# Spectral synthesis, normalised attention, and a feed-forward stage on selected rows

A Trainium2 kernel in raw Bass, and a series of changes to it. Each change is traced through the code, then its result is given.

Three stages run one after the other, each as one program per engine with semaphores as the only order between engines. Stage 1 scales spectral coefficients on the vector engine, multiplies them on the tensor engine into PSUM and stores `spec`. Stage 2 pipelines 64 blocks through numbered slots, partly unrolled in Python and partly in a register loop of four slots per trip, and writes `out` and the records `recs`. Stage 3 takes 1024 records per step into `rt`, builds `feat`, runs six layers through the five `ps_main` banks, and scatters `oc` to the rows named in `dest`. In stage 3 `rec_used` orders record reloads and scatters, `pe_layer`, `act_relu`, `dve_relu` and `dve_relo` order the layers, and `oc_free` orders the reuse of `oc`.

## The inputs

The reference program's inputs, by name, type and shape:

~~~text
x: float32 [64, 256, 257, 2]
L0_tok_sqrt_eig: float32 [1, 256, 257]
L0_tok_pct: float32 [257, 256, 256]
L0_attn_K: float32 [512, 512]
L0_attn_temperature: float32 [1]
L0_attn_bias: float32 [1]
L0_ffn_W: float32 [7, 160, 160]
L0_ffn_b: float32 [7, 160]
~~~

## The kernel

This version passes the check below. Parts that the changes do not touch are left out, as marked.

~~~python
from contextlib import ExitStack
import numpy as np
import concourse.bass as bass
from concourse import mybir
F32 = mybir.dt.float32
F32R = mybir.dt.float32r
U32 = mybir.dt.uint32
ACT = mybir.ActivationFunctionType
ALU = mybir.AluOpType
AX_X = mybir.AxisListType.X
P = 128
NB, NLAT, MMAX, NLON = 64, 256, 257, 512
TILES = NLAT // P
CH = NLON // P
EPS = 1e-5
GM = 8
GROUPS = (MMAX - 1) // GM
RING1 = 4
ROW = 40
OUT_LO, OUT_W = 128, 32
FAR = 1048576.0
HALF = NLON // 2
MID = 5
WCOLS = 3 * P + 224
TJ = 8
MAGIC = 12582912.0
def wait(eng, sem, value):
    if isinstance(value, int) and value <= 0:
        return
    eng.wait_ge(sem, value)
def stage1_spectrum(nc, ctx0, xs_in, pct_in, se_in, spec, recs):
    with ExitStack() as ctx:
        def sb(name, shape, dt=F32):
            return ctx.enter_context(nc.sbuf_tensor(name, shape, dt))
        def sem(name):
            return ctx.enter_context(nc.semaphore(name))
# ... lines 37 to 40 left out
        stage = sb("stage", [P, 2, GM, NLAT])
        rec0 = sb("rec0", [P, 32, ROW])
        bank = [ctx.enter_context(nc.psum_tensor(f"s1b{i}", [P, 2, NLAT], F32)) for i in range(8)]
        se_loaded = sem("se_loaded")
# ... lines 45 to 52 left out
        @block.sync
        def _(sp):
            def load(g, b):
                sp.dma_start(xg[:, b], xs_in[:, bass.ds(g * GM * 2, GM * 2), :]).then_inc(loaded[b], 16)
                sp.dma_start(pg[:, b], pct_in[:, bass.ds(g * GM * 2, GM * 2), :]).then_inc(loaded[b], 16)
            sp.dma_start(se[:, :], se_in).then_inc(se_loaded, 16)
            for b in range(RING1):
                load(b, b)
            with nc.sync.Fori(RING1, GROUPS - RING1 + 1, RING1) as g0:
                for b in range(RING1):
                    sp.wait_ge(summed, g0 + (b - RING1 + 1))
                    load(g0 + b, b)
            sp.wait_ge(summed, GROUPS - RING1 + 1)
            sp.dma_start(xg[:, 0, 0:2], xs_in[:, GROUPS * GM * 2:, :]).then_inc(loaded[0], 16)
            sp.dma_start(pg[:, 0, 0:2], pct_in[:, GROUPS * GM * 2:, :]).then_inc(loaded[0], 16)
        @block.vector
        def _(dve):
            def scale(g, b):
                wait(dve, summed, g - 1)
                nc.vector.tensor_tensor(
                    cg[:, b % 2], xg[:, b], se_view(g), ALU.mult).then_inc(scaled, 1)
            def se_view(g):
                v = se[:, bass.ds(g * GM * 2, GM * 2)]
                return v.unsqueeze(2).to_broadcast([P, GM * 2, P])
            nc.vector.memset(rec0[:, :, 1:ROW], 0.0).then_inc(rec_filled, 1)
            nc.vector.memset(rec0[:, :, 0:1], FAR).then_inc(rec_filled, 1)
            dve.wait_ge(se_loaded, 16)
            for b in range(RING1):
                dve.wait_ge(loaded[b], 32)
                scale(b, b)
            with nc.vector.Fori(RING1, GROUPS - RING1 + 1, RING1) as g0:
                for b in range(RING1):
                    dve.wait_ge(loaded[b], g0 * (32 // RING1) + 32)
                    scale(g0 + b, b)
            dve.wait_ge(loaded[0], 32 * (GROUPS // RING1 + 1))
            dve.wait_ge(summed, GROUPS - 1)
            nc.vector.tensor_tensor(
                cg[:, 0, 0:2], xg[:, 0, 0:2],
                se[:, GROUPS * GM * 2:].unsqueeze(2).to_broadcast([P, 2, P]), ALU.mult).then_inc(scaled, 1)
        @block.tensor
        def _(pe):
            def multiply(g, b):
                pe.wait_ge(scaled, g + 1)
                wait(pe, copied, (g - 1) * 4)
                for m in range(GM):
                    for h in range(2):
                        last = nc.tensor.matmul(bank[(b % 2) * 4 + m // 2][:, m % 2, :],
                                                cg[:, b % 2, m * 2 + h, :], pg[:, b, m * 2 + h, :],
                                                start=(h == 0), stop=(h == 1))
                last.then_inc(summed, 1)
            for b in range(RING1):
                multiply(b, b)
            with nc.tensor.Fori(RING1, GROUPS - RING1 + 1, RING1) as g0:
                for b in range(RING1):
                    multiply(g0 + b, b)
            pe.wait_ge(scaled, GROUPS + 1)
            pe.wait_ge(copied, (GROUPS - 1) * 4)
            for h in range(2):
                last = nc.tensor.matmul(bank[0][:, 0, :], cg[:, 0, h, :], pg[:, 0, h, :],
                                        start=(h == 0), stop=(h == 1))
            last.then_inc(summed, 1)
        @block.scalar
        def _(act):
            def copy_out(g, b):
                act.wait_ge(summed, g + 1)
                if isinstance(g, int):
                    wait(act, stored[b % 2], 32 * (g // 2))
                else:
                    act.wait_ge(stored[b % 2], g * 16 - 16 * (b % 2))
                for j in range(4):
                    nc.scalar.copy(stage[:, b % 2, 2 * j:2 * j + 2, :],
                                   bank[(b % 2) * 4 + j][:, :, :]).then_inc(copied, 1)
                act.wait_ge(copied, g * 4 + 4)
                for c in range(2):
                    act.dma_start(spec[:, bass.ds(g * GM + c * NLAT, GM), :],
                                  stage[c * NB:(c + 1) * NB, b % 2]).then_inc(stored[b % 2], 16)
            for b in range(RING1):
                copy_out(b, b)
            with nc.scalar.Fori(RING1, GROUPS - RING1 + 1, RING1) as g0:
                for b in range(RING1):
                    copy_out(g0 + b, b)
            act.wait_ge(summed, GROUPS + 1)
            act.wait_ge(stored[0], 32 * (GROUPS // 2))
            nc.scalar.copy(stage[:, 0, 0, :], bank[0][:, 0, :]).then_inc(copied, 1)
            act.wait_ge(copied, GROUPS * 4 + 1)
            act.dma_start(spec[:, NLAT, :], stage[0:NB, 0, 0, :]).then_inc(stored[0], 16)
            act.wait_ge(stored[0], 32 * (GROUPS // 2) + 16)
            act.wait_ge(stored[1], 32 * (GROUPS // 2))
        @block.gpsimd
        def _(pool):
            pool.wait_ge(rec_filled, 2)
            view = recs.rearrange("(p q r) w -> p q r w", p=P, r=32)
            for q in range(4):
                pool.dma_start(view[:, q], rec0[:, :, :]).then_inc(rec_stored, 16)
            pool.wait_ge(rec_stored, 64)
def stage2_blocks(nc, ctx0, K_in, temp_in, bias_in, dft_in, band_in, weight16_in, row_in, tri_in, ident_in,
                  spec, recs, out, count_i):
    with ExitStack() as ctx:
        def sb(name, shape, dt=F32):
            return ctx.enter_context(nc.sbuf_tensor(name, shape, dt))
        def sem(name):
            return ctx.enter_context(nc.semaphore(name))
# ... lines 155 to 185 left out
        v4 = sb("v4", [P, 2, TILES * 4])
        rec = sb("rec", [P, 4, TILES, ROW])
        bn1 = sb("bn1", [P, TILES, 6])
        bn2 = sb("bn2", [P, TILES, 6])
# ... lines 190 to 208 left out
        ps_dft = [ctx.enter_context(nc.psum_tensor(f"ps_dft{i}", [P, NLON], F32)) for i in range(2)]
        ps_kx = [ctx.enter_context(nc.psum_tensor(f"ps_kx{i}", [P, NLON], F32)) for i in range(2)]
        ps_av = [ctx.enter_context(nc.psum_tensor(f"ps_av{i}", [P, NLON], F32)) for i in range(2)]
        ps_l = ctx.enter_context(nc.psum_tensor("ps_l", [P, TILES, NLAT], F32))
        ps_pT = ctx.enter_context(nc.psum_tensor("ps_pT", [P, TILES, NLAT], F32))
# ... lines 214 to 249 left out
        dve_wb = sem("dve_wb")
        dve_v4 = sem("dve_v4")
        pool_l = sem("pool_l")
        pool_nmx = sem("pool_nmx")
        pool_ve = sem("pool_ve")
        pool_rstd1 = sem("pool_rstd1")
        pool_rstd2 = sem("pool_rstd2")
        pool_sc2 = sem("pool_sc2")
        pool_above = sem("pool_above")
        pool_mask = sem("pool_mask")
        pool_idx = sem("pool_idx")
        pool_rec = sem("pool_rec")
        rec_sent = [sem(f"rec_sent{i}") for i in range(4)]
        cnt_stored = sem("cnt_stored")
        block = ctx.enter_context(nc.Block())
        CONSTS = 11
        FIRST, LAST = -2, NB + 2
        LOOP = (7, NB - 5)
        def settled(eng):
            eng.nop(nofuse=True)
        def slots(eng, slot):
            for i in range(FIRST, LOOP[0]):
                slot(i, i % 4, lambda n: 0 <= n < NB)
            with eng.Fori(LOOP[0], LOOP[1] - 3, 4) as i0:
                for u in range(4):
                    slot(i0 + u, (LOOP[0] + u) % 4, lambda n: True)
            for i in range(LOOP[1], LAST + 1):
                slot(i, i % 4, lambda n: 0 <= n < NB)
        @block.sync
        def _(sp):
            for dst, src in ((dft[:, :, :], dft_in), (Kf[:, :, :], K_in), (band[:, :, :], band_in),
                             (w16[:, :], weight16_in), (tri[:, :], tri_in), (ident[:, :], ident_in),
                             (temp[:, :], temp_in.to_broadcast([P, 1])), (bias[:, :], bias_in.to_broadcast([P, 1])),
                             (rows[:, :], row_in)):
                sp.dma_start(dst, src).then_inc(const_loaded, 16)
            def load(n, k):
                sp.dma_start(xt[:, k].rearrange("p (h q) w -> p h (q w)", h=2),
                             spec[n].rearrange("(h p q) w -> p h (q w)", h=2, q=2)).then_inc(x_loaded[k], 16)
            for n in range(4):
                load(n, n)
            def slot(i, k, has):
                if has(i + 6):
                    sp.wait_ge(pe_dft, (i + 2) * 2 + 2)
                    load(i + 6, (k + 2) % 4)
                if has(i - 2):
                    sp.wait_ge(act_out, (i - 2) * 2 + 2)
                    sp.dma_start(out[i - 2].rearrange("(t p) w -> p t w", p=P),
                                 o[:, k % 2]).then_inc(out_stored[k % 2], 16)
            for i in range(FIRST, LOOP[0]):
                slot(i, i % 4, lambda n: 0 <= n < NB)
            with nc.sync.Fori(LOOP[0], LOOP[1] - 7, 4) as i0:
                for u in range(4):
                    slot(i0 + u, (LOOP[0] + u) % 4, lambda n: True)
            for i in range(LOOP[1] - 4, LAST + 1):
                slot(i, i % 4, lambda n: 0 <= n < NB)
            sp.wait_ge(out_stored[0], 16 * NB // 2)
            sp.wait_ge(out_stored[1], 16 * NB // 2)
        @block.tensor
        def _(pe):
            def product3(out_ap, pairs):
                n = len(pairs)
                for j, (whi, wlo, mhi, mlo) in enumerate(pairs):
                    nc.tensor.matmul(out_ap, whi, mhi, start=(j == 0), stop=False)
                    nc.tensor.matmul(out_ap, whi, mlo, start=False, stop=False)
                    last = nc.tensor.matmul(out_ap, wlo, mhi, start=False, stop=(j == n - 1))
                return last
            def keys(i, k):
                pe.wait_ge(dve_xTlo, i * 2 + 2)
                pe.wait_ge(act_xThi, i * 2 + 2)
                for b in range(2):
                    for e in (2 * b, 2 * b + 1):
                        last = product3(ps_kx[b][:, (e % 2) * NLAT:(e % 2 + 1) * NLAT],
                                        [(Khi[:, d, e * P:(e + 1) * P], Klo[:, d, e * P:(e + 1) * P],
                                          xThi[:, k % 2, d, :], xTlo[:, k % 2, d, :]) for d in range(CH)])
                    last.then_inc(pe_key, 1)
            def probs_T(n):
                pe.wait_ge(act_exp, n * 2 + 2)
                wait(pe, dve_pTlo, n)
                for t in range(TILES):
                    for s in range(TILES):
                        last = nc.tensor.transpose(ps_pT[:, s, t * P:(t + 1) * P],
                                                   pr[:, t, s * P:(s + 1) * P], ident[:, :])
                last.then_inc(pe_pT, 1)
            def inverse_dft(n, k):
                pe.wait_ge(x_loaded[k], n * 4 + (16 - 4 * k))
                for t in range(TILES):
                    wait(pe, dve_h, (n - 1) * 4 + 2 * t + 2)
                    for q in range(2):
                        for c in range(2):
                            last = nc.tensor.matmul(ps_dft[t][:, q * HALF:(q + 1) * HALF],
                                                    xt[:, k, c * 2 + q, t * P:(t + 1) * P],
                                                    dft[:, c * 2 + q, :], start=(c == 0), stop=(c == 1))
                    last.then_inc(pe_dft, 1)
            def attend(n, k):
                pe.wait_ge(act_pThi, n + 1)
                pe.wait_ge(dve_pTlo, n + 1)
                pe.wait_ge(act_xnhi, n + 1)
                pe.wait_ge(dve_xnlo, n + 1)
                for t in range(TILES):
                    wait(pe, dve_h2, (n - 1) * 2 + t + 1)
                    product3(ps_av[t][:, :],
                             [(pThi[:, s, t * P:(t + 1) * P], pTlo[:, s, t * P:(t + 1) * P],
                               xnhi[:, k, s, :], xnlo[:, k, s, :]) for s in range(TILES)]).then_inc(pe_av, 1)
            def rank(n, k):
                pe.wait_ge(pool_mask, n * 4 + 4)
                pe.wait_ge(act_tanh, n + 2 if not isinstance(n, int) else min(n + 2, NB))
                nc.tensor.matmul(ps_l[:, 0, 0:3], tri[:, :], mask3[:, k % 2, :], start=True, stop=False)
                nc.tensor.matmul(ps_l[:, 0, 0:3], ones[:, :], acc3[:, k % 2, :],
                                 start=False, stop=True).then_inc(pe_rank, 1)
            def x_T(n, k):
                pe.wait_ge(dve_xn, n * 2 + 2)
                wait(pe, dve_keylo, n * 2)
                wait(pe, act_keyhi, n * 2)
                for t in range(TILES):
                    for d in range(CH):
                        last = nc.tensor.transpose(ps_kx[t][:, d * P:(d + 1) * P],
                                                   xn[:, k % 2, t, d * P:(d + 1) * P], ident[:, :])
                    last.then_inc(pe_xT, 1)
            def logits(i, k):
                pe.wait_ge(dve_keylo, i * 2 + 2)
                pe.wait_ge(act_keyhi, i * 2 + 2)
                wait(pe, act_tanh, i)
                wait(pe, act_pos, i - 1)
                for t in range(TILES):
                    last = product3(ps_l[:, t, :],
                                    [(keyhi[:, e, t * P:(t + 1) * P], keylo[:, e, t * P:(t + 1) * P],
                                      xThi[:, k % 2, e, :], xTlo[:, k % 2, e, :]) for e in range(CH)])
                last.then_inc(pe_logit, 1)
# ... lines 378 to 461 left out
        def _(dve):
# ... lines 463 to 568 left out
            slots(nc.vector, slot)
        @block.gpsimd
        def _(pool):
            def slot(i, k, has):
                if has(i - 1):
                    pool.wait_ge(act_tanh, i)
                    wait(pool, act_exp, (i - 1) * 2)
                    nc.gpsimd.tensor_tensor(lg[:, :, :], th[:, :, :], band[:, :, :], ALU.add).then_inc(pool_l, 1)
                    pool.wait_ge(dve_max, i * 2)
                    settled(pool)
                    nc.gpsimd.tensor_scalar(nmx[:, :], mx[:, :], -1.0, None, ALU.mult).then_inc(pool_nmx, 1)
                if has(i - 2):
                    n, r2 = i - 2, k % 2
                    pool.wait_ge(dve_mv2, n * 2 + 2)
                    settled(pool)
                    nc.gpsimd.tensor_scalar(ve[:, 1, :], mv2[:, r2, :, 1], EPS, None, ALU.add).then_inc(pool_ve, 1)
                    pool.wait_ge(pool_ve, n + 1 + (min(n + 4, NB) if isinstance(n, int) else n + 4))
                    nc.gpsimd.tensor_tensor(rstd2[:, r2, :], ve[:, 1, :], mhalf[:, :], ALU.pow).then_inc(pool_rstd2, 1)
                    pool.wait_ge(pool_rstd2, n + 1)
                    wait(pool, act_out, (n - 1) * 2)
                    settled(pool)
                    nc.gpsimd.tensor_scalar(sc2[:, r2, :], rstd2[:, r2, :], 1.0, None, ALU.add).then_inc(pool_sc2, 1)
                    for t in range(TILES):
                        nc.gpsimd.tensor_scalar(sh2[:, r2, t:t + 1], mv2[:, r2, t, 0:1], rstd2[:, r2, t:t + 1], -1.0,
                                                ALU.mult, ALU.mult).then_inc(pool_sc2, 1)
                if has(i - 3):
# ... lines 595 to 601 left out
                    settled(pool)
                    nc.gpsimd.tensor_scalar(nom[:, :], mask3[:, r2, 0:2], -FAR, FAR, ALU.mult,
                                            ALU.add).then_inc(pool_idx, 1)
                    pool.wait_ge(pool_idx, n * 3 + 1)
                    nc.gpsimd.tensor_tensor(fidx[:, :], pos[:, r2, 0:2], nom[:, :], ALU.add).then_inc(pool_idx, 1)
                    pool.wait_ge(pool_idx, n * 3 + 2)
                    settled(pool)
                    nc.gpsimd.tensor_copy(idx[:, r4, :], fidx[:, :]).then_inc(pool_idx, 1)
                    nc.gpsimd.tensor_copy(rec[:, r4, :, 0], rows[:, :]).then_inc(pool_rec, 1)
                    nc.gpsimd.tensor_copy(rec[:, r4, :, 1:5],
                                          v4[:, r2, :].rearrange("p (t g) -> p t g", t=TILES)).then_inc(pool_rec, 1)
                    nc.gpsimd.tensor_copy(rec[:, r4, :, 5], x2[:, r2, :, 29]).then_inc(pool_rec, 1)
                    pool.wait_ge(act_out, n * 2 + 2)
                    settled(pool)
                    nc.gpsimd.tensor_copy(rec[:, r4, :, 8:ROW],
                                          o[:, r2, :, OUT_LO:OUT_LO + OUT_W]).then_inc(pool_rec, 1)
                    pool.wait_ge(pool_rec, n * 4 + 4)
                    pool.wait_ge(pool_idx, n * 3 + 3)
                    settled(pool)
                    nc.gpsimd.tensor_scalar(rows[:, :], rows[:, :], float(NLAT * 16), None, ALU.add)
                    for t in range(TILES):
                        nc.gpsimd.indirect_dma_start(
                            out=recs[:, :], out_offset=bass.IndirectOffsetOnAxis(ap=idx[:, r4, t:t + 1], axis=0),
                            in_=rec[:, r4, t, :], in_offset=None, bounds_check=NB * NLAT - 1,
                            oob_is_err=False).then_inc(rec_sent[r4], 16)
                if has(i - 2):
                    n, r2 = i - 2, k % 2
                    pool.wait_ge(dve_x2, n * 2 + 2)
                    settled(pool)
                    nc.gpsimd.tensor_scalar(above[:, :, :], x2[:, r2, :, 0:2], 0.5, None, ALU.is_ge).then_inc(pool_above, 1)
                    pool.wait_ge(pool_above, n + 1)
                    nc.gpsimd.tensor_tensor(mask3[:, r2, 0:2], above[:, :, 0], above[:, :, 1], ALU.mult).then_inc(pool_mask, 1)
                    nc.gpsimd.tensor_copy(acc3[:, r2, 0:1], acc3[:, 1 - r2, 2:3]).then_inc(pool_mask, 1)
                    pool.wait_ge(pool_mask, n * 4 + 2)
                    nc.gpsimd.tensor_tensor(acc3[:, r2, 1:2], acc3[:, r2, 0:1], mask3[:, r2, 0:1],
                                            ALU.add).then_inc(pool_mask, 1)
                    pool.wait_ge(pool_mask, n * 4 + 3)
                    nc.gpsimd.tensor_tensor(acc3[:, r2, 2:3], acc3[:, r2, 1:2], mask3[:, r2, 1:2],
                                            ALU.add).then_inc(pool_mask, 1)
                    if not isinstance(n, int) or n + 1 < NB:
                        pool.wait_ge(pool_mask, n * 4 + 4)
                if has(i + 2):
                    n, r4 = i + 2, (k + 2) % 4
                    pool.wait_ge(dve_mv1, n * 2 + 2)
                    settled(pool)
                    nc.gpsimd.tensor_scalar(ve[:, 0, :], mv1[:, r4, :, 1], EPS, None, ALU.add).then_inc(pool_ve, 1)
                    pool.wait_ge(pool_ve, (max(n - 3, 0) if isinstance(n, int) else n - 3) + n + 1)
                    wait(pool, dve_xn, (n - 3) * 2)
                    nc.gpsimd.tensor_tensor(rstd1[:, r4, :], ve[:, 0, :], mhalf[:, :], ALU.pow).then_inc(pool_rstd1, 1)
            pool.wait_ge(const_loaded, 16 * 9)
            pool.wait_ge(consts_set, 5)
            slots(nc.gpsimd, slot)
            for r in range(4):
                pool.wait_ge(rec_sent[r], 32 * (NB // 4))
            nc.gpsimd.tensor_copy(count_i[:, :], pos[:, (NB - 1) % 2, 2:3])
def stage3_ffn(nc, W1_in, Wm_in, W7_in, bias_in, sel_in, iota_in, ident_in, recs, out, count_i):
    with ExitStack() as ctx:
        def sb(name, shape, dt=F32):
            return ctx.enter_context(nc.sbuf_tensor(name, shape, dt))
        def sem(name):
            return ctx.enter_context(nc.semaphore(name))
        W1f = sb("W1f", [64, 6, P])
        W1h = sb("W1h", [64, 6, P], F32R)
        W1l = sb("W1l", [64, 6, P])
        W1 = sb("W1", [64, 6, P], F32R)
        Wf = sb("Wf", [P, MID, WCOLS])
        Whi = sb("Whi", [P, MID, WCOLS], F32R)
        Wlo = sb("Wlo", [P, MID, WCOLS], F32R)
        W7 = sb("W7", [P, 5])
        fb = sb("fb", [P, 13])
        sel = sb("sel", [64, 2])
        iota = sb("iota", [P, 16])
        ident = sb("ident3", [P, P])
        rt = sb("rt", [P, 1, TJ, ROW])
        n16 = sb("n16", [P, TJ, 4])
        oph = sb("oph", [P, TJ], F32R)
        feat = sb("feat", [P, TJ, 64])
        xin = sb("xin", [64, TJ * P], F32R)
        act_f = sb("act_f", [P, 2, 5, 512])
        act_hi = sb("act_hi", [P, 2, 5, 512], F32R)
        act_lo = sb("act_lo", [P, 2, 5, 512], F32R)
        res = sb("res", [P, 4, 2 * TJ])
        hot = sb("hot", [P, 2 * TJ, 16])
        oc = sb("oc", [P, TJ, OUT_W])
        dest = sb("dest", [P, TJ], U32)
        ps_main = [ctx.enter_context(nc.psum_tensor(f"ps_main{i}", [P, 512], F32)) for i in range(5)]
        ps_x = [ctx.enter_context(nc.psum_tensor(f"ps_x{i}", [P, 512], F32)) for i in range(2)]
        ps_y = ctx.enter_context(nc.psum_tensor("ps_y", [P, 2 * TJ], F32))
        w_loaded = sem("w_loaded")
        w_hi = sem("w_hi")
        w_lo = sem("w_lo")
        w1_lo = sem("w1_lo")
        feat_zero = sem("feat_zero")
        rec_loaded = sem("rec_loaded")
        rec_used = sem("rec_used")
        oc_free = sem("oc_free")
        feat_part = sem("feat_part")
        feat_made = sem("feat_made")
        feat_T = sem("feat_T")
        xin_made = sem("xin_made")
        pe_layer = sem("pe_layer")
        act_relu = sem("act_relu")
        dve_relu = sem("dve_relu")
        dve_relo = sem("dve_relo")
        pe_y = sem("pe_y")
        dve_res = sem("dve_res")
        dve_hot = sem("dve_hot")
        scattered = sem("scattered")
        block = ctx.enter_context(nc.Block())
        LAYERS = MID + 1
        order = (0, 1, 2, 3, 4)
        def steps(eng, body):
            count = eng.value_load(count_i[0:1, 0:1], min_val=0, max_val=NB * NLAT)
            with eng.Fori(0, NB * NLAT // (TJ * P)) as s:
                with eng.If(count > s * (TJ * P)):
                    body(s)
        @block.sync
        def _(sp):
            for dst, src in ((W1f[:, :, :], W1_in), (Wf[:, :, :], Wm_in), (W7[:, :], W7_in), (fb[:, :], bias_in),
                             (sel[:, :], sel_in), (iota[:, :], iota_in), (ident[:, :], ident_in)):
                sp.dma_start(dst, src).then_inc(w_loaded, 16)
            def body(s):
                sp.wait_ge(rec_used, s + 1)
                sp.dma_start(rt[:, 0], recs[bass.ds(s * (TJ * P), TJ * P), :]
                             .rearrange("(p j) w -> p j w", p=P)).then_inc(rec_loaded, 16)
            steps(nc.sync, body)
        @block.vector
        def _(dve):
            nc.vector.memset(feat[:, :, :], 0.0).then_inc(feat_zero, 1)
            nc.vector.memset(rt[:, 0], 0.0).then_inc(rec_used, 1)
            dve.wait_ge(w_loaded, 16 * 7)
            dve.wait_ge(w_hi, 2)
            nc.vector.tensor_tensor(Wlo[:, :, :], Wf[:, :, :], Whi[:, :, :].bitcast(F32), ALU.subtract).then_inc(w_lo, 1)
            nc.vector.tensor_tensor(W1l[:, :, :], W1f[:, :, :], W1h[:, :, :].bitcast(F32), ALU.subtract).then_inc(w1_lo, 1)
            dve.wait_ge(w1_lo, 1)
            nc.vector.tensor_scalar(W1l[:, :, :], W1l[:, :, :], sel[:, 1:2], None, ALU.mult).then_inc(w1_lo, 1)
            dve.wait_ge(w1_lo, 2)
            nc.vector.scalar_tensor_tensor(
                out=W1[:, :, :].rearrange("p a b -> p (a b)"), in0=W1h[:, :, :].bitcast(F32).rearrange("p a b -> p (a b)"),
                scalar=sel[:, 0:1], in1=W1l[:, :, :].rearrange("p a b -> p (a b)"), op0=ALU.mult, op1=ALU.add).then_inc(w_lo, 1)
            dve.wait_ge(feat_zero, 1)
            def body(s):
                r = rt[:, 0]
                v = r[:, :, 1:5]
                dve.wait_ge(rec_loaded, s * 16 + 16)
                nc.vector.tensor_scalar(n16[:, :, :], v, 0.0, 16.0, ALU.is_gt, ALU.mult).then_inc(feat_part, 1)
                nc.vector.tensor_copy(oph[:, :], r[:, :, 5]).then_inc(feat_part, 1)
                dve.wait_ge(feat_part, s * 2 + 2)
                f4 = feat[:, :, :].rearrange("p j (q w) -> p j q w", q=2)
                for at in (0, 4):
                    nc.vector.tensor_tensor(f4[:, :, :, at:at + 2], n16[:, :, :].rearrange("p j (b q) -> p j q b", q=2),
                                            v.rearrange("p j (b q) -> p j q b", q=2), ALU.subtract).then_inc(feat_made, 1)
                high = oph[:, :].bitcast(F32).unsqueeze(2).to_broadcast([P, TJ, 2])
                for at in (2, 6):
                    nc.vector.tensor_copy(f4[:, :, :, at], high).then_inc(feat_made, 1)
                nc.vector.tensor_tensor(f4[:, :, :, 3], r[:, :, 5].unsqueeze(2).to_broadcast([P, TJ, 2]), high,
                                        ALU.subtract).then_inc(feat_made, 1)
                for L in range(LAYERS):
                    for i, g in enumerate(order):
                        done = s * (5 * LAYERS) + (5 * L + i + 1)
                        dve.wait_ge(pe_layer, done)
                        if L < LAYERS - 1:
                            dve.wait_ge(act_relu, s * (5 * MID) + (5 * L + i + 1))
                        col = (L if g < 4 else 6 + L)
                        nc.vector.tensor_scalar(act_f[:, L % 2, g], ps_main[g][:, :], fb[:, col:col + 1], 0.0,
                                                ALU.add, ALU.max).then_inc(dve_relu, 1)
                        if L < LAYERS - 1:
                            dve.wait_ge(dve_relu, done)
                            nc.vector.tensor_tensor(act_lo[:, L % 2, g], act_f[:, L % 2, g],
                                                    act_hi[:, L % 2, g].bitcast(F32), ALU.subtract).then_inc(dve_relo, 1)
                dve.wait_ge(pe_y, s + 1)
                nc.vector.tensor_scalar(res[:, 0], ps_y[:, :], fb[:, 12:13], -1.0, ALU.add, ALU.max).then_inc(dve_res, 1)
                dve.wait_ge(dve_res, s * 4 + 1)
                nc.vector.tensor_scalar(res[:, 1], res[:, 0], 16.0, MAGIC, ALU.min, ALU.add).then_inc(dve_res, 1)
                dve.wait_ge(dve_res, s * 4 + 2)
                nc.vector.tensor_scalar(res[:, 2], res[:, 1], -MAGIC, 0.0, ALU.add, ALU.max).then_inc(dve_res, 1)
                dve.wait_ge(dve_res, s * 4 + 3)
                nc.vector.tensor_scalar(res[:, 3], res[:, 2], 15.0, None, ALU.min).then_inc(dve_res, 1)
                dve.wait_ge(dve_res, s * 4 + 4)
                nc.vector.tensor_tensor(hot[:, :, :], iota[:, :].unsqueeze(1).to_broadcast([P, 2 * TJ, 16]),
                                        res[:, 3].unsqueeze(2).to_broadcast([P, 2 * TJ, 16]), ALU.is_equal).then_inc(dve_hot, 1)
                dve.wait_ge(dve_hot, s + 1)
                dve.wait_ge(oc_free, s + 1)
                for q in range(2):
                    nc.vector.scalar_tensor_tensor(out=oc[:, :, q * 16:(q + 1) * 16], in0=hot[:, q * TJ:(q + 1) * TJ],
                                                   scalar=2.0, in1=r[:, :, 8 + q * 16:24 + q * 16],
                                                   op0=ALU.mult, op1=ALU.add)
                nc.vector.tensor_copy(dest[:, :], r[:, :, 0]).then_inc(rec_used, 1)
            steps(nc.vector, body)
        @block.scalar
        def _(act):
            act.wait_ge(w_loaded, 16 * 7)
            nc.scalar.copy(Whi[:, :, :], Wf[:, :, :]).then_inc(w_hi, 1)
            nc.scalar.copy(W1h[:, :, :], W1f[:, :, :]).then_inc(w_hi, 1)
            def body(s):
                act.wait_ge(feat_T, s + 1)
                for a in range(2):
                    nc.scalar.copy(xin[:, a * 512:(a + 1) * 512], ps_x[a][0:64, :]).then_inc(xin_made, 1)
                for L in range(LAYERS - 1):
                    for i, g in enumerate(order):
                        act.wait_ge(pe_layer, s * (5 * LAYERS) + (5 * L + i + 1))
                        col = (L if g < 4 else 6 + L)
                        nc.scalar.activation(act_hi[:, L % 2, g], ps_main[g][:, :], ACT.Relu,
                                             bias=fb[:, col:col + 1]).then_inc(act_relu, 1)
            steps(nc.scalar, body)
        @block.tensor
        def _(pe):
            pe.wait_ge(w_loaded, 16 * 7)
            pe.wait_ge(w_lo, 2)
            def body(s):
                pe.wait_ge(feat_made, s * 5 + 5)
                pe.nop(nofuse=True)
                for j in range(TJ):
                    last = nc.tensor.transpose(ps_x[j // 4][0:64, (j % 4) * P:(j % 4 + 1) * P], feat[:, j, :], ident[:, :])
                last.then_inc(feat_T, 1)
                pe.wait_ge(xin_made, s * 2 + 2)
                for g in range(4):
                    nc.tensor.matmul(ps_main[g][:, :], W1[:, g // 2, :], xin[:, (g % 2) * 512:(g % 2 + 1) * 512],
                                     start=True, stop=True).then_inc(pe_layer, 1)
                for g in range(4):
                    last = nc.tensor.matmul(ps_main[4][:, :], W1[:, 2 + g, :], xin[:, (g % 2) * 512:(g % 2 + 1) * 512],
                                            start=(g == 0), stop=(g == 3))
                last.then_inc(pe_layer, 1)
                for L in range(1, LAYERS):
                    src = (L - 1) % 2
                    def ready(i):
                        pe.wait_ge(dve_relo, s * (5 * MID) + (5 * (L - 1) + i + 1))
                    def product(out_ap, lo, hi, cols, g, start, stop):
                        w = L - 1
                        nc.tensor.matmul(out_ap, Whi[lo:hi, w, cols], act_hi[lo:hi, src, g], start=start, stop=False)
                        nc.tensor.matmul(out_ap, Whi[lo:hi, w, cols], act_lo[lo:hi, src, g], start=False, stop=False)
                        return nc.tensor.matmul(out_ap, Wlo[lo:hi, w, cols], act_hi[lo:hi, src, g], start=False, stop=stop)
                    def main(g):
                        ready(g)
                        product(ps_main[g][:, :], 0, P, slice(0, P), g, True, False)
                    def rest(g):
                        product(ps_main[g][:, :], 32 * g, 32 * g + 32, slice(P, 2 * P), 4, False, True).then_inc(pe_layer, 1)
                    main(0)
                    main(1)
                    main(2)
                    ready(4)
                    rest(0)
                    rest(1)
                    rest(2)
                    main(3)
                    rest(3)
                    for g in range(4):
                        at = 2 * P + 96 - 32 * g
                        product(ps_main[4][:, :], 0, P, slice(at, at + P), g, g == 0, False)
                    product(ps_main[4][:, :], 0, P, slice(2 * P + 224, 3 * P + 224), 4, False, True).then_inc(pe_layer, 1)
                pe.wait_ge(dve_relu, s * (5 * LAYERS) + 5 * LAYERS)
                for q in range(2):
                    for j in range(TJ):
                        g = q * 2 + j // 4
                        c = slice((j % 4) * P, (j % 4 + 1) * P)
                        a = (LAYERS - 1) % 2
                        nc.tensor.matmul(ps_y[:, q * TJ + j:q * TJ + j + 1], act_f[:, a, g, c], W7[:, 0:1],
                                         start=True, stop=False)
                        last = nc.tensor.matmul(ps_y[:, q * TJ + j:q * TJ + j + 1], act_f[:, a, 4, c], W7[:, 1 + g:2 + g],
                                                start=False, stop=True)
                last.then_inc(pe_y, 1)
            steps(nc.tensor, body)
        @block.gpsimd
        def _(pool):
            nc.gpsimd.memset(oc[:, :, :], 0.0).then_inc(oc_free, 1)
            out_rows = out.rearrange("n k (g w) -> (n k g) w", w=OUT_W)
            def body(s):
                pool.wait_ge(rec_used, s + 2)
                pool.nop(nofuse=True)
                for j in range(TJ):
                    nc.gpsimd.indirect_dma_start(
                        out=out_rows, out_offset=bass.IndirectOffsetOnAxis(ap=dest[:, j:j + 1], axis=0),
                        in_=oc[:, j, :], in_offset=None, bounds_check=NB * NLAT * (NLON // OUT_W) - 1,
                        oob_is_err=False).then_inc(scattered, 16)
                pool.wait_ge(scattered, s * (16 * TJ) + 16 * TJ)
                pool.sem_inc(oc_free, 1)
            steps(nc.gpsimd, body)
def build(nc, xs, pct, se, K, temp, bias, W1, Wm, W7, fb, dft, band, w16, row, tri, ident, sel, iota, out):
    ctx = ExitStack()
    with ctx:
        spec = nc.dram_tensor("spec", (NB, 2 * NLAT, NLAT), F32, kind="Internal").ap()
        recs = nc.dram_tensor("recs", (NB * NLAT, ROW), F32, kind="Internal").ap()
        count_i = ctx.enter_context(nc.sbuf_tensor("count_i", [P, 1], U32))
        stage1_spectrum(nc, ctx, xs, pct, se, spec, recs)
        stage2_blocks(nc, ctx, K, temp, bias, dft, band, w16, row, tri, ident, spec, recs, out, count_i)
        stage3_ffn(nc, W1, Wm, W7, fb, sel, iota, ident, recs, out, count_i)
def constants():
    p = np.arange(P)[:, None].astype(np.float64)
    j = np.arange(HALF)[None, :].astype(np.float64)
    dft = np.zeros((P, 4, HALF))
    for q in range(2):
        m = 2 * p + q
        angle = 2 * np.pi * np.mod(m * j, NLON) / NLON
# ... lines 895 to 901 left out
    w16 = np.tile(16.0 - np.arange(16), 4)[None, :].repeat(P, 0)
# ... lines 903 to 912 left out
def ffn_layout(W, b):
    T = W.transpose(0, 2, 1)
    W1 = np.zeros((64, 6, P), W.dtype)
    for q in range(2):
        for r, d in enumerate((0, 1, 30, 30, 0, 1, 30)):
            W1[32 * q + r, q] = T[0, d, 0:P]
            for g in (2 * q, 2 * q + 1):
                W1[32 * q + r, 2 + g, 32 * g:32 * g + 32] = T[0, d, P:]
    Wm = np.zeros((P, MID, WCOLS), W.dtype)
    for w in range(MID):
        t = T[1 + w]
        Wm[:, w, 0:P] = t[0:P, 0:P]
# ... lines 925 to 937 left out
def kernel(**inputs):
# ... lines 939 to 941 left out
    x = np.asarray(inputs["x"])
    xs = x.reshape(NB, 2, P, MMAX, 2).transpose(2, 3, 1, 4, 0).reshape(P, MMAX * 2, P)
    pct = np.asarray(inputs["L0_tok_pct"]).reshape(MMAX, 2, P, NLAT).transpose(2, 0, 1, 3).reshape(P, MMAX * 2, NLAT)
    se = np.asarray(inputs["L0_tok_sqrt_eig"])[0].reshape(2, P, MMAX).transpose(1, 2, 0).reshape(P, MMAX * 2)
    K = np.asarray(inputs["L0_attn_K"]).reshape(CH, P, NLON).transpose(1, 0, 2)
# ... lines 947 to 951 left out
    for name, a in arrays.items():
        a = np.ascontiguousarray(a)
        sent[f"in_{name}_dram"] = a
        args.append(nc.dram_tensor(f"in_{name}_dram", a.shape, mybir.dt.from_np(a.dtype), kind="ExternalInput").ap())
    args.append(nc.dram_tensor("out_0_dram", (NB, NLAT, NLON), F32, kind="ExternalOutput").ap())
# ... lines 957 to 960 left out
~~~

## The check

Each version is built for the chip and then run in the instruction-level simulator with its race detector on. The run must end, and the outputs must be finite and agree with the reference within bounds. A version can fail by a data race (a PSUM bank conflict among them), a semaphore race, a deadlock, NaN or inf, wrong values, a read of memory that it has not written, or a refusal by the build. The simulator fills memory that was never written with NaN and refuses most reads of bytes that still belong to an earlier tile.

## Change 1, to the kernel above

This one passes the check and is taken as given; some later changes start from it.

~~~diff
--- before.py
+++ after.py
@@ -264,7 +264,7 @@
         block = ctx.enter_context(nc.Block())
         CONSTS = 11
         FIRST, LAST = -2, NB + 2
-        LOOP = (7, NB - 5)
+        LOOP = (3, NB - 5)
         def settled(eng):
             eng.nop(nofuse=True)
         def slots(eng, slot):
@@ -672,7 +672,7 @@
         sel = sb("sel", [64, 2])
         iota = sb("iota", [P, 16])
         ident = sb("ident3", [P, P])
-        rt = sb("rt", [P, 1, TJ, ROW])
+        rt = sb("rt", [P, 2, TJ, ROW])
         n16 = sb("n16", [P, TJ, 4])
         oph = sb("oph", [P, TJ], F32R)
         feat = sb("feat", [P, TJ, 64])
@@ -692,9 +692,8 @@
         w_lo = sem("w_lo")
         w1_lo = sem("w1_lo")
         feat_zero = sem("feat_zero")
-        rec_loaded = sem("rec_loaded")
+        rec_loaded = [sem(f"rec_loaded{i}") for i in range(2)]
         rec_used = sem("rec_used")
-        oc_free = sem("oc_free")
         feat_part = sem("feat_part")
         feat_made = sem("feat_made")
         feat_T = sem("feat_T")
@@ -721,14 +720,14 @@
                              (sel[:, :], sel_in), (iota[:, :], iota_in), (ident[:, :], ident_in)):
                 sp.dma_start(dst, src).then_inc(w_loaded, 16)
             def body(s):
-                sp.wait_ge(rec_used, s + 1)
+                if True:
+                    sp.wait_ge(rec_used, s)
                 sp.dma_start(rt[:, 0], recs[bass.ds(s * (TJ * P), TJ * P), :]
-                             .rearrange("(p j) w -> p j w", p=P)).then_inc(rec_loaded, 16)
+                             .rearrange("(p j) w -> p j w", p=P)).then_inc(rec_loaded[0], 16)
             steps(nc.sync, body)
         @block.vector
         def _(dve):
             nc.vector.memset(feat[:, :, :], 0.0).then_inc(feat_zero, 1)
-            nc.vector.memset(rt[:, 0], 0.0).then_inc(rec_used, 1)
             dve.wait_ge(w_loaded, 16 * 7)
             dve.wait_ge(w_hi, 2)
             nc.vector.tensor_tensor(Wlo[:, :, :], Wf[:, :, :], Whi[:, :, :].bitcast(F32), ALU.subtract).then_inc(w_lo, 1)
@@ -743,7 +742,8 @@
             def body(s):
                 r = rt[:, 0]
                 v = r[:, :, 1:5]
-                dve.wait_ge(rec_loaded, s * 16 + 16)
+                dve.wait_ge(rec_loaded[0], s * 16 + 16)
+                dve.wait_ge(feat_T, s)
                 nc.vector.tensor_scalar(n16[:, :, :], v, 0.0, 16.0, ALU.is_gt, ALU.mult).then_inc(feat_part, 1)
                 nc.vector.tensor_copy(oph[:, :], r[:, :, 5]).then_inc(feat_part, 1)
                 dve.wait_ge(feat_part, s * 2 + 2)
@@ -781,7 +781,7 @@
                 nc.vector.tensor_tensor(hot[:, :, :], iota[:, :].unsqueeze(1).to_broadcast([P, 2 * TJ, 16]),
                                         res[:, 3].unsqueeze(2).to_broadcast([P, 2 * TJ, 16]), ALU.is_equal).then_inc(dve_hot, 1)
                 dve.wait_ge(dve_hot, s + 1)
-                dve.wait_ge(oc_free, s + 1)
+                dve.wait_ge(scattered, s * (16 * TJ))
                 for q in range(2):
                     nc.vector.scalar_tensor_tensor(out=oc[:, :, q * 16:(q + 1) * 16], in0=hot[:, q * TJ:(q + 1) * TJ],
                                                    scalar=2.0, in1=r[:, :, 8 + q * 16:24 + q * 16],
@@ -850,6 +850,7 @@
                         product(ps_main[4][:, :], 0, P, slice(at, at + P), g, g == 0, False)
                     product(ps_main[4][:, :], 0, P, slice(2 * P + 224, 3 * P + 224), 4, False, True).then_inc(pe_layer, 1)
                 pe.wait_ge(dve_relu, s * (5 * LAYERS) + 5 * LAYERS)
+                pe.wait_ge(dve_res, s * 4)
                 for q in range(2):
                     for j in range(TJ):
                         g = q * 2 + j // 4
@@ -863,10 +864,9 @@
             steps(nc.tensor, body)
         @block.gpsimd
         def _(pool):
-            nc.gpsimd.memset(oc[:, :, :], 0.0).then_inc(oc_free, 1)
             out_rows = out.rearrange("n k (g w) -> (n k g) w", w=OUT_W)
             def body(s):
-                pool.wait_ge(rec_used, s + 2)
+                pool.wait_ge(rec_used, s + 1)
                 pool.nop(nofuse=True)
                 for j in range(TJ):
                     nc.gpsimd.indirect_dma_start(
@@ -874,7 +874,7 @@
                         in_=oc[:, j, :], in_offset=None, bounds_check=NB * NLAT * (NLON // OUT_W) - 1,
                         oob_is_err=False).then_inc(scattered, 16)
                 pool.wait_ge(scattered, s * (16 * TJ) + 16 * TJ)
-                pool.sem_inc(oc_free, 1)
+                pool.nop(nofuse=True)
             steps(nc.gpsimd, body)
 def build(nc, xs, pct, se, K, temp, bias, W1, Wm, W7, fb, dft, band, w16, row, tri, ident, sel, iota, out):
     ctx = ExitStack()
~~~

## Change 2, on top of change 1

~~~diff
--- before.py
+++ after.py
@@ -760,12 +760,11 @@
                     for i, g in enumerate(order):
                         done = s * (5 * LAYERS) + (5 * L + i + 1)
                         dve.wait_ge(pe_layer, done)
-                        if L < LAYERS - 1:
-                            dve.wait_ge(act_relu, s * (5 * MID) + (5 * L + i + 1))
                         col = (L if g < 4 else 6 + L)
                         nc.vector.tensor_scalar(act_f[:, L % 2, g], ps_main[g][:, :], fb[:, col:col + 1], 0.0,
                                                 ALU.add, ALU.max).then_inc(dve_relu, 1)
                         if L < LAYERS - 1:
+                            dve.wait_ge(act_relu, s * (5 * MID) + (5 * L + i + 1))
                             dve.wait_ge(dve_relu, done)
                             nc.vector.tensor_tensor(act_lo[:, L % 2, g], act_f[:, L % 2, g],
                                                     act_hi[:, L % 2, g].bitcast(F32), ALU.subtract).then_inc(dve_relo, 1)
@@ -815,6 +814,7 @@
                     last = nc.tensor.transpose(ps_x[j // 4][0:64, (j % 4) * P:(j % 4 + 1) * P], feat[:, j, :], ident[:, :])
                 last.then_inc(feat_T, 1)
                 pe.wait_ge(xin_made, s * 2 + 2)
+                pe.wait_ge(dve_relu, s * (5 * LAYERS))
                 for g in range(4):
                     nc.tensor.matmul(ps_main[g][:, :], W1[:, g // 2, :], xin[:, (g % 2) * 512:(g % 2 + 1) * 512],
                                      start=True, stop=True).then_inc(pe_layer, 1)
~~~

The vector engine's `act_relu` wait moves from before its `ps_main` read to before the `act_lo` subtraction, and the tensor engine gains a `dve_relu` wait. Two things are to be checked: whether the scalar and vector reads of one `ps_main[g]`, both released by `pe_layer`, are safe without an order between them, and whether both reads are complete before the tensor engine overwrites that bank.

At `L = 0`, `g = 0`, the scalar line `act.wait_ge(pe_layer, s * (5 * LAYERS) + (5 * L + i + 1))` and the vector line `dve.wait_ge(pe_layer, done)` ask for the same value, 1 in step 0. After it the scalar `activation` and the vector `tensor_scalar` each read `ps_main[g][:, :]`: 512 fp32 columns, 2048 bytes, on 128 partitions. That is one whole bank. The `act_relu` wait now stands behind the vector read, and the scalar engine has no wait on the vector engine at that point. One increment of `pe_layer` releases both reads. The Trainium skill, "PSUM — Partial Sum Buffer", counts two reads by different engines on one bank and quadrant as a collision.

Before the tensor engine writes the bank in the next layer, `ready(i)` waits on `dve_relo`, raised by a subtraction that follows both `act_relu` and `dve_relu`. The new `dve_relu` wait covers the last layer's reads. The overwrite is held, but nothing orders the two reads of `ps_main[0]`, so they race in the first layer.

Verdict: it fails with a data race.

Result: the version failed with a data race.

~~~text
PsumBankConflict: PSUM bank conflict (core 0): Activation READ(ps_main0) and the earlier DVE READ(ps_main0) both use PSUM bank 0, partitions 0-31, and nothing orders them: the earlier instruction is DVE instruction #1974 and engine Activation is only synchronized with DVE instructions through #1973. Two engines may not access one 2048-byte PSUM bank within the same 32-partition quadrant at the same time, reads included and whether or not their bytes overlap (here partitions 0-127 on DVE and 0-127 on Activation): the bank is one single-ported RAM per partition and the hardware does not arbitrate. On trn2 the NEFF runs to completion and NRT reports TRAINIUM_NC_ERROR_TYPE_PSUM_COLLISION (NRT_EXEC_COMPLETED_WITH_ERR, code 1004), a colliding read can return corrupted data and a colliding Activation or DVE write is mostly dropped; measured for every pairing of a PE write, an Activation read or write and a DVE read or write in one block, clean across quadrants and across banks. Order the two with a semaphore wait, or put them on different banks. (neuron-cc's scheduler fences such pairs, in a pass concourse does not run; Tile serializes the accesses to each PSUM bank.)
[cut]
~~~

## Change 3, to the kernel above

~~~diff
--- before.py
+++ after.py
@@ -264,7 +264,7 @@
         block = ctx.enter_context(nc.Block())
         CONSTS = 11
         FIRST, LAST = -2, NB + 2
-        LOOP = (7, NB - 5)
+        LOOP = (3, NB - 5)
         def settled(eng):
             eng.nop(nofuse=True)
         def slots(eng, slot):
@@ -672,7 +672,7 @@
         sel = sb("sel", [64, 2])
         iota = sb("iota", [P, 16])
         ident = sb("ident3", [P, P])
-        rt = sb("rt", [P, 1, TJ, ROW])
+        rt = sb("rt", [P, 2, TJ, ROW])
         n16 = sb("n16", [P, TJ, 4])
         oph = sb("oph", [P, TJ], F32R)
         feat = sb("feat", [P, TJ, 64])
@@ -766,6 +766,7 @@
                         nc.vector.tensor_scalar(act_f[:, L % 2, g], ps_main[g][:, :], fb[:, col:col + 1], 0.0,
                                                 ALU.add, ALU.max).then_inc(dve_relu, 1)
                         if L < LAYERS - 1:
+                            dve.wait_ge(act_relu, s * (5 * MID) + (5 * L + i + 1))
                             dve.wait_ge(dve_relu, done)
                             nc.vector.tensor_tensor(act_lo[:, L % 2, g], act_f[:, L % 2, g],
                                                     act_hi[:, L % 2, g].bitcast(F32), ALU.subtract).then_inc(dve_relo, 1)
@@ -781,7 +782,7 @@
                 nc.vector.tensor_tensor(hot[:, :, :], iota[:, :].unsqueeze(1).to_broadcast([P, 2 * TJ, 16]),
                                         res[:, 3].unsqueeze(2).to_broadcast([P, 2 * TJ, 16]), ALU.is_equal).then_inc(dve_hot, 1)
                 dve.wait_ge(dve_hot, s + 1)
-                dve.wait_ge(oc_free, s + 1)
+                dve.wait_ge(scattered, s * (16 * TJ))
                 for q in range(2):
                     nc.vector.scalar_tensor_tensor(out=oc[:, :, q * 16:(q + 1) * 16], in0=hot[:, q * TJ:(q + 1) * TJ],
                                                    scalar=2.0, in1=r[:, :, 8 + q * 16:24 + q * 16],
@@ -815,6 +816,7 @@
                     last = nc.tensor.transpose(ps_x[j // 4][0:64, (j % 4) * P:(j % 4 + 1) * P], feat[:, j, :], ident[:, :])
                 last.then_inc(feat_T, 1)
                 pe.wait_ge(xin_made, s * 2 + 2)
+                pe.wait_ge(dve_relu, s * (5 * LAYERS))
                 for g in range(4):
                     nc.tensor.matmul(ps_main[g][:, :], W1[:, g // 2, :], xin[:, (g % 2) * 512:(g % 2 + 1) * 512],
                                      start=True, stop=True).then_inc(pe_layer, 1)
~~~

The stage 2 loop starts at slot 3, `rt` gains an unused half, `act_relu` and `dve_relu` waits are added, and the vector engine waits on `scattered` instead of `oc_free`. Two things are to be checked: whether every register-computed wait in `stage2_blocks` has the right value from slot 3, and whether the gpsimd memset of `oc` is ordered before the first vector writes to `oc`.

From slot 3 the printed branches serve blocks 0 and up, so `has` would be true in Python as well. On gpsimd the two `pool_ve` waits give 7 and 8 at slot 3, equal to the integer forms, and `(n - 1) * 2` gives 0, which is met. None of these values breaks stage 2.

`oc` has two writers. The gpsimd engine runs `nc.gpsimd.memset(oc[:, :, :], 0.0).then_inc(oc_free, 1)`, and the vector engine writes it with two `scalar_tensor_tensor` instructions per step. At step 0 the removed wait asked for `oc_free` at 1, the memset's own increment. The new one, `dve.wait_ge(scattered, s * (16 * TJ))`, asks for 0 and is met at the start.

The other vector waits in step 0 are on `rec_loaded`, `pe_layer`, `act_relu`, `pe_y` and its own counts. The sync, scalar and tensor engines behind them wait on loads and on semaphores of the vector, scalar and tensor engines, none raised by gpsimd. The memset and the first vector write of `oc` are therefore unordered, and a late memset would put zeros over results.

Verdict: it fails with a data race.

Result: the version failed with a data race.

~~~text
RaceCondition: Single-core race (core 0)
WRITE(oc) without proper synchronization with prior op WRITE(oc) which is Pool instruction #1547, but this WRITE is only synchronized with Pool instructions through #1546.
Prior Instruction I-5806 :  PL Memset out=[dt.float32@oc_set:[[256, 128], [1, 256]]] mode=Const constant=0  update:S[oc_free]++1
Current Instruction I-5300 : DVE TensorScalarPtr wait:S[scattered]>=R[DVE_tmp_5297] out=[dt.float32@oc_set:[[256, 128], [32, 8], [1, 16]]] in=[dt.float32@hot_set:[[256, 128], [1, 128]], 2, dt.float32@rt_set+8:[[640, 128], [40, 8], [1, 16]]] op0=AluOpType.mult reverse0=False op1=AluOpType.add reverse1=False apply_transpose=False is_tensor_scalar_addr=False is_scalar_tensor_tensor=True is_tensor_tensor_scan=False negate_second_output=False 
~~~

## Change 4, on top of change 1

~~~diff
--- before.py
+++ after.py
@@ -766,6 +766,7 @@
                         nc.vector.tensor_scalar(act_f[:, L % 2, g], ps_main[g][:, :], fb[:, col:col + 1], 0.0,
                                                 ALU.add, ALU.max).then_inc(dve_relu, 1)
                         if L < LAYERS - 1:
+                            dve.wait_ge(act_relu, s * (5 * MID) + (5 * L + i + 1))
                             dve.wait_ge(dve_relu, done)
                             nc.vector.tensor_tensor(act_lo[:, L % 2, g], act_f[:, L % 2, g],
                                                     act_hi[:, L % 2, g].bitcast(F32), ALU.subtract).then_inc(dve_relo, 1)
@@ -810,11 +811,11 @@
             pe.wait_ge(w_lo, 2)
             def body(s):
                 pe.wait_ge(feat_made, s * 5 + 5)
-                pe.nop(nofuse=True)
                 for j in range(TJ):
                     last = nc.tensor.transpose(ps_x[j // 4][0:64, (j % 4) * P:(j % 4 + 1) * P], feat[:, j, :], ident[:, :])
                 last.then_inc(feat_T, 1)
                 pe.wait_ge(xin_made, s * 2 + 2)
+                pe.wait_ge(dve_relu, s * (5 * LAYERS))
                 for g in range(4):
                     nc.tensor.matmul(ps_main[g][:, :], W1[:, g // 2, :], xin[:, (g % 2) * 512:(g % 2 + 1) * 512],
                                      start=True, stop=True).then_inc(pe_layer, 1)
@@ -867,14 +868,12 @@
             out_rows = out.rearrange("n k (g w) -> (n k g) w", w=OUT_W)
             def body(s):
                 pool.wait_ge(rec_used, s + 1)
-                pool.nop(nofuse=True)
                 for j in range(TJ):
                     nc.gpsimd.indirect_dma_start(
                         out=out_rows, out_offset=bass.IndirectOffsetOnAxis(ap=dest[:, j:j + 1], axis=0),
                         in_=oc[:, j, :], in_offset=None, bounds_check=NB * NLAT * (NLON // OUT_W) - 1,
                         oob_is_err=False).then_inc(scattered, 16)
                 pool.wait_ge(scattered, s * (16 * TJ) + 16 * TJ)
-                pool.nop(nofuse=True)
             steps(nc.gpsimd, body)
 def build(nc, xs, pct, se, K, temp, bias, W1, Wm, W7, fb, dft, band, w16, row, tri, ident, sel, iota, out):
     ctx = ExitStack()
~~~

The `nop` instructions in the stage 3 tensor and gpsimd bodies are removed, and waits on `act_relu` and `dve_relu` are added. Two things are to be checked: whether the `feat_made` wait alone keeps every transpose from reading `feat` before it is written, and whether the `rec_used` wait alone keeps every `indirect_dma_start` from reading `dest` and `oc` before they are written.

Five vector instructions write `feat` in a step: subtractions at columns 0 and 4, copies at 2 and 6, and one subtraction into column 3. Each raises `feat_made`, so `s * 5 + 5` needs all five of step `s`. The memset of `feat` is awaited by `dve.wait_ge(feat_zero, 1)`, ahead of every step. Eight F32 transposes follow the wait. The Trainium skill, "TensorE: Matmul & The Clock Gate", states that matmuls stay in program order. An F32 matmul loads its own weights, so there is no separate weight load to be pulled ahead. The first transpose is held, so the other seven are.

`rec_used` rises once per step, on the copy into `dest`, issued after both writes of `oc`; that increment is unchanged. The Trainium skill, "DMA: Bandwidth & Descriptors", states that a DMA's semaphore wait happens on the issuing sequencer before dispatch, so all eight scatters stay behind `rec_used` at `s + 1`. `oc` and `dest` are rewritten only after `scattered` reaches `s * (16 * TJ)`. The added `act_relu` wait repeats an earlier value, and `dve_relu` at 30 times `s` was awaited in step `s - 1`.

Verdict: it passes the check.

Result: the version passed the check.
